# A change to a kernel

A Trainium2 kernel in Tile for eight cores. Each change is traced through the code before it is run; then its result is given, and at the end why.

## The inputs

From the reference program:

~~~python
kernel_name = 'mk_conv_seq_d1_conv_nchw128_1b53e5'
~~~

The reference program's inputs, by name, type and shape, before any split over the cores:

~~~text
x: bfloat16 [16, 128, 64, 64]
L0_conv_fc1_w: bfloat16 [256, 128]
L0_conv_fc1_b: bfloat16 [256]
L0_conv_dw_w: bfloat16 [256, 1, 3, 3]
L0_conv_dw_b: bfloat16 [256]
L0_conv_in_proj_w: bfloat16 [512, 256]
L0_conv_in_proj_b: bfloat16 [512]
L0_conv_x_proj_w: bfloat16 [2, 48, 256]
L0_conv_dt_proj_w: bfloat16 [2, 256, 16]
L0_conv_dt_proj_b: bfloat16 [2, 256]
L0_conv_A_log: bfloat16 [2, 256, 16]
L0_conv_Ds: bfloat16 [2, 256]
L0_conv_out_norm_w: bfloat16 [256]
L0_conv_out_norm_b: bfloat16 [256]
L0_conv_out_proj_w: bfloat16 [256, 256]
L0_conv_out_proj_b: bfloat16 [256]
L0_conv_norm_w: bfloat16 [256]
L0_conv_norm_b: bfloat16 [256]
L0_conv_fc2_w: bfloat16 [128, 256]
L0_conv_fc2_b: bfloat16 [128]
~~~

## The kernel

This version passes the check below.

~~~python
from contextlib import ExitStack
import concourse.bass as bass
import concourse.tile as tile
from concourse import mybir
from concourse.masks import make_identity
F32 = mybir.dt.float32
BF = mybir.dt.bfloat16
A = mybir.AluOpType
ACT = mybir.ActivationFunctionType
AX = mybir.AxisListType
TC = 128
NT = 32
NU = 16
CH = 512
GC = 16
NG = 128 // GC
def input_shard_spec():
    return {"x": (("core_a", "core_b", "hbm"), None, None, None)}
def kernel(tc, ins, outs):
    nc = tc.nc
    P = 128
    w = {k[len("L0_conv_"):]: v for k, v in ins.items() if k.startswith("L0_conv_")}
    x = ins["x"]
    out_v = outs[0].rearrange("(r b) c h w -> b c r (h w)", b=2)
    with ExitStack() as es:
        es.enter_context(nc.allow_non_contiguous_dma(reason="small parameter loads"))
        es.enter_context(nc.allow_low_precision(reason="bf16 activations"))
        pool = lambda name, bufs, space=None: es.enter_context(
            tc.tile_pool(name=name, bufs=bufs, **({"space": space} if space else {})))
        cst = pool("cst", 1)
        wk = pool("wk", 2)
        mn = pool("mn", 2)
        dr = pool("dr", 1, bass.MemoryType.DRAM)
        psA = pool("psA", 2, bass.MemoryType.PSUM)
        psY = pool("psY", 1, bass.MemoryType.PSUM)
        psF = pool("psF", 3, bass.MemoryType.PSUM)
        def ps():
            return psF.tile([P, CH], F32, name="psf")
        def big(name, shape=(P, 2, CH)):
            return wk.tile(list(shape), BF, name=name, tag="big", bufs=8)
        def small(name, shape=(P, CH)):
            return wk.tile(list(shape), BF, name=name, tag="small", bufs=4)
        uD = [dr.tile([8, P, TC], BF, name=f"uD{t}") for t in range(NT)]
        dtD = [dr.tile([8, P, TC], BF, name=f"dtD{t}") for t in range(NT)]
        bcD = [dr.tile([4, 2, 16, TC], BF, name=f"bcD{t}") for t in range(NT)]
        yD = [dr.tile([P, 8, TC], BF, name=f"yD{t}") for t in range(NU)]
        xiD = [dr.tile([P, 2, CH], BF, name=f"xiD{f}") for f in range(NU)]
        zD = [dr.tile([P, 2, CH], BF, name=f"zD{f}") for f in range(NU)]
        live = {}
        def a_load(f):
            xt = big("xt", (P, 2, 2, 256))
            rows = []
            for sl, lb in ((0, f), (1, NT - 1 - f)):
                r0, r1 = max(0, 2 * lb - 1), min(64, 2 * lb + 3)
                rows.append((r0 - (2 * lb - 1), r1 - r0))
                nc.sync.dma_start(out=xt[:, sl, :, 0:(r1 - r0) * 64],
                                  in_=x[:, :, r0:r1, :].rearrange("b c h w -> c b (h w)"))
            live["xt", f] = (xt, rows)
        s1 = small("s1", (P, 2, P))
        nc.scalar.dma_start(out=s1[:], in_=w["fc1_w"][:, :].rearrange("(h p) c -> p h c", p=P))
        a_load(0)
        ident = cst.tile([P, P], BF, name="ident")
        make_identity(nc, ident[:])
        vecs = [("dw_w", 18), ("fc1_b", 2), ("dw_b", 2), ("in_proj_b", 4), ("dt_proj_b", 4), ("out_norm_w", 2),
                ("out_norm_b", 2), ("out_proj_b", 2), ("norm_w", 2), ("norm_b", 2), ("fc2_b", 1), ("Ds", 4)]
        nv = sum(n for _, n in vecs)
        n1 = sum(n for _, n in vecs[:5])
        vb = cst.tile([P, nv], BF, name="vb")
        vf = cst.tile([P, nv], F32, name="vf")
        col = {}
        o = 0
        for name, n in vecs:
            col[name] = o
            o += n
        def load_vecs(part):
            for i, (name, n) in enumerate(part):
                o = col[name]
                if name == "dw_w":
                    nc.sync.dma_start(out=vb[:, o:o + n].rearrange("p (h t) -> p h t", h=2),
                                      in_=w["dw_w"][:, :, :, :].rearrange("(h p) o y x -> p h (o y x)", p=P))
                    continue
                src = w[name][:].rearrange("(h p) -> p h", p=P) if len(w[name].shape) == 1 else \
                    w[name][:, :].rearrange("k (h p) -> p (k h)", p=P)
                nc.sync.dma_start(out=vb[:, o:o + n], in_=src)
        load_vecs(vecs[:5])
        nc.vector.tensor_copy(vf[:, 0:n1], vb[:, 0:n1])
        def vec(name, i=0):
            return vf[:, col[name] + i:col[name] + i + 1]
        def transposed(dst, src_ap, rows, copy=nc.scalar.copy):
            p0 = ps()
            nc.tensor.matmul(p0[:, 0:rows], src_ap, ident[0:rows, 0:rows], start=True, stop=True)
            copy(dst, p0[:, 0:rows])
        stg = big("stg", (P, 4, 256))
        nc.sync.dma_start(out=stg[:], in_=w["in_proj_w"][:, :].rearrange("(h p) c -> p h c", p=P))
        s2 = small("s2", (48, 2, 256))
        nc.sync.dma_start(out=s2[:], in_=w["x_proj_w"][:, :, :].rearrange("k d c -> d k c"))
        s3 = small("s3", (P, 2, 2, 16))
        nc.sync.dma_start(out=s3[:], in_=w["dt_proj_w"][:, :, :].rearrange("k (h p) r -> p k h r", p=P))
        al = small("al", (P, P))
        for s in range(8):
            k, h = s // 4, s % 2
            nc.sync.dma_start(out=al[s * 16:(s + 1) * 16, :],
                              in_=w["A_log"][k, h * P:(h + 1) * P, :].rearrange("(c g) n -> c (g n)", g=8))
        pads = [cst.tile([P, 2, 2, 2, 4, 66], BF, name=f"pad{i}") for i in range(1)]
        for t in pads:
            nc.vector.memset(t[:], 0.0)
        fc1T = cst.tile([P, 256], BF, name="fc1T")
        for h in range(2):
            transposed(fc1T[:, h * P:(h + 1) * P], s1[:, h, :], P, nc.vector.tensor_copy)
        diag = cst.tile([P, 2, 9, P], BF, name="diag")
        for h in range(2):
            for t in range(9):
                i = col["dw_w"] + h * 9 + t
                nc.vector.tensor_scalar(diag[:, h, t, :], ident[:], vf[:, i:i + 1], None, A.mult)
        def a_fc1(f, sl):
            pad = pads[0]
            xt, rows = live["xt", f]
            d0, nr = rows[sl]
            for h in range(2):
                p0 = ps()
                pv = p0[:, 0:2 * nr * 64]
                nc.tensor.matmul(pv, fc1T[:, h * P:(h + 1) * P], xt[:, sl, :, 0:nr * 64], start=True, stop=True)
                if d0 > 0:
                    nc.vector.memset(pad[:, h, sl, :, 0:d0, :], 0.0)
                if d0 + nr < 4:
                    nc.vector.memset(pad[:, h, sl, :, d0 + nr:4, :], 0.0)
                if nr == 4:
                    nc.scalar.activation(pad[:, h, sl, :, :, 1:65].rearrange("p b r c -> p (b r) c"),
                                         pv.rearrange("p (r c) -> p r c", c=64), ACT.Identity, bias=vec("fc1_b", h))
                else:
                    for b in range(2):
                        nc.scalar.activation(pad[:, h, sl, b, d0:d0 + nr, 1:65],
                                             pv.rearrange("p (b r c) -> p b r c", b=2, c=64)[:, b],
                                             ACT.Identity, bias=vec("fc1_b", h))
        def a_conv(f):
            pad = pads[0]
            banks = live["conv", f] = []
            for h in range(2):
                p0 = ps()
                for t in range(9):
                    dy, dx = t // 3, t % 3
                    nc.tensor.matmul(p0[:], diag[:, h, t, :],
                                     pad[:, h, :, :, dy:dy + 2, dx:dx + 64].rearrange("p s b r c -> p (s b) r c"),
                                     start=t == 0, stop=t == 8)
                banks.append(p0)
        def a_silu(f):
            h2 = live["h2", f] = big("h2")
            for h, p0 in enumerate(live.pop(("conv", f))):
                nc.scalar.activation(h2[:, h, :], p0[:], ACT.Silu, bias=vec("dw_b", h))
        def b_in(f):
            h2 = live["h2", f]
            xi = live["xi", f] = big("xi")
            zz = big("zz")
            for o in range(4):
                p0 = ps()
                for ci in range(2):
                    nc.tensor.matmul(p0[:], inT[:, ci, o * P:(o + 1) * P], h2[:, ci, :], start=ci == 0, stop=ci == 1)
                nc.scalar.activation((xi if o < 2 else zz)[:, o % 2, :], p0[:], ACT.Silu, bias=vec("in_proj_b", o))
            nc.sync.dma_start(out=xiD[f][:], in_=xi[:])
            nc.sync.dma_start(out=zD[f][:], in_=zz[:])
        def rev(k, ap):
            return ap if k == 0 else ap[:, ::-1]
        def b_xp(f, k):
            xi = live["xi", f]
            p0 = ps()
            for ci in range(2):
                nc.tensor.matmul(p0[:], xpT[:, k, ci, :], rev(k, xi[:, ci, :]), start=ci == 0, stop=ci == 1)
            dbl = live["dbl", f, k] = small("dbl")
            nc.scalar.copy(dbl[:], p0[:])
            for sl, t in ((0, f), (1, NT - 1 - f)):
                nc.sync.dma_start(out=bcD[t][k * 2:k * 2 + 2].rearrange("b a n t -> (a n) b t"),
                                  in_=dbl[16:48, sl * 2 * TC:(sl + 1) * 2 * TC].rearrange("p (b t) -> p b t", b=2))
        def c_dt(f):
            xi = live["xi", f]
            du = wk.tile([P, 2, 2, 8, TC], BF, name="du", tag="huge", bufs=1)
            dt, ut = du[:, 0], du[:, 1]
            for k in range(2):
                dbl = live["dbl", f, k]
                for h in range(2):
                    p1 = ps()
                    nc.tensor.matmul(p1[:], dtT[:, k, h, :], dbl[:], start=True, stop=True)
                    sv = lambda t: t[:, :, k * 4:k * 4 + 4, :].rearrange("p s (b h) t -> p s b h t", h=2)[:, :, :, h, :]
                    nc.scalar.activation(sv(dt), p1[:].rearrange("p (s b t) -> p s b t", s=2, b=2), ACT.Softplus,
                                         bias=vec("dt_proj_b", k * 2 + h))
                    nc.vector.tensor_tensor(sv(ut), sv(dt), rev(k, xi[:, h, :]).rearrange("p (s b t) -> p s b t", s=2, b=2), A.mult)
            nc.sync.dma_start(out=dtD[f][:, :, :].rearrange("s c t -> c s t"), in_=dt[:, 0, :, :])
            live["du", f] = (dt, ut)
        def c_store(f):
            dt, ut = live.pop(("du", f))
            g = NT - 1 - f
            for dst, src in ((uD[f], ut[:, 0, :, :]), (dtD[g], dt[:, 1, :, :]), (uD[g], ut[:, 1, :, :])):
                nc.sync.dma_start(out=dst[:, :, :].rearrange("s c t -> c s t"), in_=src)
        a_fc1(0, 0)
        a_fc1(0, 1)
        a_conv(0)
        a_silu(0)
        inT = cst.tile([P, 2, 512], BF, name="inT", tag="inT")
        for o in range(4):
            for ci in range(2):
                transposed(inT[:, ci, o * P:(o + 1) * P], stg[:, o, ci * P:(ci + 1) * P], P,
                           nc.scalar.copy if ci else nc.vector.tensor_copy)
        b_in(0)
        xpT = cst.tile([P, 2, 2, P], BF, name="xpT")
        nc.gpsimd.memset(xpT[:], 0.0)
        for k in range(2):
            for ci in range(2):
                transposed(xpT[:, k, ci, 0:48], s2[:, k, ci * P:(ci + 1) * P], 48, nc.vector.tensor_copy)
        dtT = cst.tile([P, 2, 2, P], BF, name="dtT")
        nc.gpsimd.memset(dtT[:], 0.0)
        for k in range(2):
            for h in range(2):
                p0 = ps()
                nc.tensor.matmul(p0[0:16, 0:P], s3[:, k, h, :], ident[:], start=True, stop=True)
                nc.vector.tensor_copy(dtT[0:16, k, h, :], p0[0:16, 0:P])
        b_xp(0, 0)
        b_xp(0, 1)
        c_dt(0)
        c_store(0)
        an = wk.tile([P, 8, 16], BF, name="an", bufs=1)
        nc.scalar.activation(an[:].rearrange("p g n -> p (g n)"), al[:], ACT.Exp)
        wa = cst.tile([P, 8, 16, 8, 16], BF, name="wa")
        mask = mn.tile([P, 16, 8, 16], BF, name="mask", tag="ub", bufs=4)
        nc.vector.tensor_scalar(mask[:], ident[:].rearrange("p (s c) -> p c s", c=16).unsqueeze(3).broadcast_to([P, 16, 8, 16]),
                                -1.0, None, A.mult)
        for g in range(8):
            nc.vector.tensor_tensor(wa[:, g, :, :, :], mask[:],
                                    an[:, g, :].unsqueeze(1).unsqueeze(1).broadcast_to([P, 16, 8, 16]), A.mult)
        aT = [cst.tile([P, GC, TC + 1], F32, name=f"aT{i}") for i in range(3)]
        for t in aT:
            nc.gpsimd.memset(t[:, :, 0:1], 0.0)
        cX = [cst.tile([P, 8, TC], BF, name=f"cX{i}") for i in range(2)]
        for t in cX:
            nc.gpsimd.memset(t[:], 0.0)
        HB = [cst.tile([P, P * (TC + 1 + i)], BF, name=f"H{i}") for i in range(2)]
        H = [h[:, 0:P * (TC + 1)].rearrange("p (c t) -> p c t", c=P) for h in HB]
        HL = [HB[1][:, i * P * 65:(i + 1) * P * 65].rearrange("p (c t) -> p c t", c=P) for i in range(2)]
        chunk = {}
        def load_chunk(t):
            dtm = mn.tile([P, 8, TC], BF, name="dtm")
            nc.sync.dma_start(out=dtm[:], in_=dtD[t][:, :, :].rearrange("s (c g) t -> (s c) g t", g=8))
            bp = mn.tile([P, TC], BF, name="bp")
            for s in range(4):
                nc.sync.dma_start(out=bp[s * 32:s * 32 + 32, :],
                                  in_=bcD[t][s, 0, :, :].rearrange("n t -> (n t)").unsqueeze(0).broadcast_to([2, 16 * TC]))
            chunk[t] = (dtm, bp)
        def load_cx(t):
            for s in range(8):
                nc.sync.dma_start(out=cX[t % 2][s * 16:(s + 1) * 16, s, :], in_=bcD[t][s // 2, 1, :, :])
        ubs = {}
        def load_ub(i):
            t, g = divmod(i, NG)
            if t > NT:
                return
            t = min(t, NT - 1)
            ub = ubs[i] = mn.tile([P, GC, TC], BF, name="ub", bufs=4)
            nc.sync.dma_start(
                out=ub[:].rearrange("p c t -> p (c t)"),
                in_=uD[t][:, g * GC:(g + 1) * GC, :].rearrange("s c t -> s (c t)").unsqueeze(1).broadcast_to([8, 16, GC * TC]))
        def group(t, g):
            hc, hp = H[t % 2], H[(t + 1) % 2]
            dtm, bp = chunk[t]
            i = t * NG + g
            ub, at = ubs.pop(i), aT[i % 3]
            for hf in range(2):
                pa = psA.tile([P, 8, TC], F32, name="pa")
                for cg in range(8):
                    nc.tensor.matmul(pa[:, cg, :], wa[:, cg, 2 * g + hf, :, :].rearrange("p s n -> p (s n)"),
                                     dtm[:, cg, :], start=True, stop=True)
                nc.scalar.activation(at[:, hf * 8:hf * 8 + 8, 1:TC + 1], pa[:], ACT.Exp)
            bt = mn.tile([P, GC, TC + 1], BF, name="bt", bufs=3)
            if t == 0:
                nc.gpsimd.memset(bt[:, :, 0:1], 0.0)
            else:
                nc.scalar.copy(bt[:, :, 0:1], hp[:, g * GC:(g + 1) * GC, TC:TC + 1])
            (nc.vector if t == 0 and g < 2 else nc.gpsimd).tensor_tensor(bt[:, :, 1:TC + 1], ub[:], bp[:].unsqueeze(1).broadcast_to([P, GC, TC]), A.mult)
            nc.vector.tensor_tensor_scan(hc[:, g * GC:(g + 1) * GC, :].rearrange("p c t -> p (c t)"),
                                         at[:].rearrange("p c t -> p (c t)"), bt[:].rearrange("p c t -> p (c t)"),
                                         0.0, A.mult, A.add)
            load_ub(i + 3)
        def group_half(g, hf):
            t = NT - 1
            dtm, bp = chunk[t]
            i = (t + hf) * NG + g
            ub = ubs.pop(i)
            at = aT[i % 3][:].rearrange("p c t -> p (c t)")[:, 0:GC * 65]
            atv = at.rearrange("p (c t) -> p c t", c=GC)
            nc.gpsimd.memset(atv[:, :, 0:1], 0.0)
            pa = psA.tile([P, GC, 64], F32, name="pa")
            for c in range(GC):
                nc.tensor.matmul(pa[:, c, :], wa[:, c % 8, 2 * g + c // 8, :, :].rearrange("p s n -> p (s n)"),
                                 dtm[:, c % 8, hf * 64:hf * 64 + 64], start=True, stop=True)
            nc.scalar.activation(atv[:, :, 1:65], pa[:], ACT.Exp)
            bt = mn.tile([P, GC, TC + 1], BF, name="bt", bufs=3)
            bt = bt[:].rearrange("p c t -> p (c t)")[:, 0:GC * 65]
            btv = bt.rearrange("p (c t) -> p c t", c=GC)
            nc.scalar.copy(btv[:, :, 0:1], H[0][:, g * GC:(g + 1) * GC, TC:TC + 1] if hf == 0 else
                           HL[0][:, g * GC:(g + 1) * GC, 64:65])
            nc.gpsimd.tensor_tensor(btv[:, :, 1:65], ub[:, :, hf * 64:hf * 64 + 64],
                                    bp[:, hf * 64:hf * 64 + 64].unsqueeze(1).broadcast_to([P, GC, 64]), A.mult)
            nc.vector.tensor_tensor_scan(HL[hf][:, g * GC:(g + 1) * GC, :].rearrange("p c t -> p (c t)"), at, bt, 0.0, A.mult, A.add)
            load_ub(i + 3)
        yts = {}
        def contract(t, hf, i0, i1):
            if i0 == 0:
                yts["p"] = psY.tile([P, 64, 8], F32, name="yp")
            yp, cx = yts["p"], cX[t % 2]
            hc, o = (HL[hf], 1) if t == NT - 1 else (H[t % 2], 1 + hf * 64)
            for i in range(i0, i1):
                n = min(8, 64 - i)
                nc.tensor.matmul(yp[:, i:i + n, :], hc[:, :, o + i],
                                 cx[:, :, hf * 64 + i:hf * 64 + i + n].rearrange("p s t -> p t s"), start=True, stop=True)
        def evac(t, hf):
            if hf == 0:
                yts[t] = mn.tile([P, 8, TC], BF, name="yt", bufs=2)
            yt, yp = yts[t], yts["p"]
            nc.scalar.copy(yt[:, 0:4, hf * 64:hf * 64 + 64], yp[:, :, 0:4].rearrange("p t s -> p s t"))
            o = 64 - hf * 64
            nc.scalar.copy(yt[:, 4:8, o:o + 64][:, :, ::-1], yp[:, :, 4:8].rearrange("p t s -> p s t"))
            if hf == 1 and t < NU:
                nc.sync.dma_start(out=yD[t][:], in_=yt[:])
        ones = cst.tile([P, P], BF, name="ones")
        opbc = cst.tile([P, 2], F32, name="opbc")
        f2W = cst.tile([P, 2, P], BF, name="f2W")
        bfin = cst.tile([P, 1], F32, name="bfin")
        eps = cst.tile([P, 1], F32, name="eps")
        cd = cst.tile([P, P], BF, name="cd")
        co = cst.tile([P, P], BF, name="co")
        ld = cst.tile([P, 2, 2, P], BF, name="ld")
        def back_constants_0():
            load_vecs(vecs[5:])
        def back_constants_1():
            nc.vector.tensor_copy(vf[:, n1:], vb[:, n1:])
            nc.vector.memset(ones[:], 1.0 / 256)
            nc.vector.memset(co[:], -1.0 / 256)
            nc.vector.memset(eps[:], 1e-6)
            nc.vector.tensor_tensor(cd[:], ident[:], ones[:], A.subtract)
            dsum = wk.tile([P, 2], F32, name="dsum")
            ds = col["Ds"]
            nc.vector.tensor_tensor(dsum[:], vf[:, ds:ds + 2], vf[:, ds + 2:ds + 4], A.add)
            for ci in range(2):
                for o in range(2):
                    nc.vector.tensor_scalar(ld[:, ci, o, :], (cd if ci == o else co)[:], dsum[:, ci:ci + 1], None, A.mult)
        def back_constants_2():
            opWB = cst.tile([P, 2, 2, 256], BF, name="opWB", tag="inT")
            opW, opB = live["opWB"] = opWB[:, 0], opWB[:, 1]
            s4 = big("s4", (P, 2, 256))
            nc.sync.dma_start(out=s4[:], in_=w["out_proj_w"][:, :].rearrange("(h p) c -> p h c", p=P))
            for ci in range(2):
                p0 = ps()
                for o in range(2):
                    nc.tensor.matmul(p0[:, o * P:(o + 1) * P], s4[:, o, ci * P:(ci + 1) * P], ident[:], start=True, stop=True)
                mu = wk.tile([P, 1], F32, name="mu")
                nc.vector.tensor_reduce(mu[:], p0[:, 0:256], AX.X, A.add)
                nc.vector.tensor_scalar(mu[:], mu[:], 1.0 / 256, None, A.mult)
                nc.vector.tensor_scalar(opW[:, ci, :], p0[:, 0:256], mu[:], vec("out_norm_w", ci), A.subtract, A.mult)
                nc.vector.tensor_scalar(opB[:, ci, :], p0[:, 0:256], mu[:], vec("out_norm_b", ci), A.subtract, A.mult)
            p0 = ps()
            ob = col["out_proj_b"]
            for h in range(2):
                nc.tensor.matmul(p0[:, 0:1], ones[:], vb[:, ob + h:ob + h + 1], start=h == 0, stop=h == 1)
            mu = wk.tile([P, 1], F32, name="mu")
            nc.vector.tensor_copy(mu[:], p0[:, 0:1])
            nc.vector.tensor_scalar(opbc[:], vf[:, ob:ob + 2], mu[:], None, A.subtract)
            s5 = small("s5", (P, 256))
            nc.sync.dma_start(out=s5[:], in_=w["fc2_w"][:, :])
            f2T = live["f2T"] = small("f2T", (P, 2, P))
            for ci in range(2):
                p0 = ps()
                nc.tensor.matmul(p0[:, 0:P], s5[:, ci * P:(ci + 1) * P], ident[:], start=True, stop=True)
                nc.vector.tensor_copy(f2T[:, ci, :], p0[:, 0:P])
                nc.vector.tensor_scalar(f2W[:, ci, :], p0[:, 0:P], vec("norm_w", ci), None, A.mult)
        def back_constants_3():
            f2T = live["f2T"]
            p0 = ps()
            nb = col["norm_b"]
            for ci in range(2):
                nc.tensor.matmul(p0[:, 0:1], f2T[:, ci, :], vb[:, nb + ci:nb + ci + 1], start=ci == 0, stop=ci == 1)
            nc.vector.tensor_tensor(bfin[:], vec("fc2_b"), p0[:, 0:1], A.add)
        bk = {}
        def rstds(sqs):
            banks, rs = [], []
            for sq in sqs:
                p0 = ps()
                for h in range(2):
                    nc.tensor.matmul(p0[:], ones[:], sq[:, h, :], start=h == 0, stop=h == 1)
                banks.append(p0)
            for p0 in banks:
                nc.scalar.activation(p0[:], p0[:], ACT.Ln, bias=eps[:])
            for p0 in banks:
                r = small("rs")
                nc.scalar.activation(r[:], p0[:], ACT.Exp, scale=-0.5)
                rs.append(r[:].unsqueeze(1).broadcast_to([P, 2, CH]))
            return rs
        def back_load(t):
            f = NT - 1 - t
            yo, xi, zz = big("yo", (P, 8, TC)), big("xi2"), big("zz2")
            nc.sync.dma_start(out=yo[:], in_=yD[f][:])
            nc.sync.dma_start(out=xi[:], in_=xiD[f][:])
            nc.sync.dma_start(out=zz[:], in_=zD[f][:])
            xr = small("xr")
            for sl, lb in ((0, f), (1, t)):
                nc.sync.dma_start(out=xr[:].rearrange("p (s b t) -> p s b t", s=2, b=2)[:, sl],
                                  in_=x[:, :, 2 * lb:2 * lb + 2, :].rearrange("b c h w -> c b (h w)"))
            bk[t] = dict(yo=yo, xi=xi, zz=zz, xr=xr)
        def back_centre(t):
            d = bk[t]
            yt, yo, xi = yts.pop(t), d["yo"], d["xi"]
            sq = d["sq"] = big("sq")
            yc = d["yc"] = big("yc")
            for o in range(2):
                p0 = ps()
                for sl in range(2):
                    n = 0
                    pv = p0[:, sl * 256:sl * 256 + 256]
                    y0, y1 = (yo, yt) if sl == 0 else (yt, yo)
                    for ci in range(2):
                        cw = (cd if ci == o else co)[:]
                        k0 = y0[:, 0:4, :].rearrange("p (b h) t -> p b h t", h=2)[:, :, ci, :]
                        k1 = y1[:, 4:8, :].rearrange("p (b h) t -> p b h t", h=2)[:, ::-1, ci, :]
                        for wt, src in ((cw, k0), (cw, k1), (ld[:, ci, o, :], xi[:, ci, sl * 256:sl * 256 + 256])):
                            nc.tensor.matmul(pv, wt, src, start=n == 0, stop=n == 5)
                            n += 1
                nc.scalar.activation(sq[:, o, :], p0[:], ACT.Square)
                nc.scalar.copy(yc[:, o, :], p0[:])
        def back_norms(t, u):
            d, e = bk.get(t), bk.get(u)
            rs = rstds(([d["sq"]] if d else []) + ([e["sq2"]] if e else []))
            if e:
                nc.vector.tensor_tensor(e["vv"][:], e["vv"][:], rs[-1], A.mult)
            if d:
                yc, zz = d["yc"], d["zz"]
                nc.vector.tensor_tensor(yc[:], yc[:], rs[0], A.mult)
                nc.vector.tensor_tensor(yc[:], yc[:], zz[:], A.mult)
        def back_out(t):
            d = bk[t]
            yc, zz = d["yc"], d["zz"]
            opW, opB = live["opWB"]
            vv = d["vv"] = big("vv")
            sq2 = d["sq2"] = big("sq2")
            for o in range(2):
                p0 = ps()
                for i, (wt, src) in enumerate(((opB, zz), (opW, yc))):
                    for ci in range(2):
                        nc.tensor.matmul(p0[:], wt[:, ci, o * P:(o + 1) * P], src[:, ci, :], start=i + ci == 0, stop=i + ci == 2)
                nc.scalar.activation(sq2[:, o, :], p0[:], ACT.Square, bias=opbc[:, o:o + 1])
                nc.scalar.activation(vv[:, o, :], p0[:], ACT.Identity, bias=opbc[:, o:o + 1])
        def back_fin(t):
            d = bk.pop(t)
            f = NT - 1 - t
            p0 = ps()
            nc.tensor.matmul(p0[:], ident[:], d["xr"][:], start=True, stop=False)
            for ci in range(2):
                nc.tensor.matmul(p0[:], f2W[:, ci, :], d["vv"][:, ci, :], start=False, stop=ci == 1)
            last = t >= NT - 2
            for hf in range(2 if last else 1):
                n = 256 if last else CH
                lo = hf * n
                mine = small("mine", (P, n))
                nc.scalar.activation(mine[:], p0[:, lo:lo + n], ACT.Identity, bias=bfin[:])
                every = mn.tile([P, 8, n], BF, name="every", tag="ub", bufs=4) if last else \
                    wk.tile([P, 8, n], BF, name="every", tag="huge", bufs=1)
                with tc.collective(replica_groups=[list(range(8))], shared_outs=[every[:]], sems=1) as cc:
                    (recv,) = cc.sems
                    cc.remote_dma_broadcast_einops(every[:], mine[:], remote_sem=recv, repeat="R p f -> S p R f")
                    cc.wait_inc(recv, 16, acquire=[every[:]])
                for sl, lb in ((0, f), (1, t)):
                    for b in range(2):
                        o = (sl * 2 + b) * TC - lo
                        if 0 <= o < n:
                            nc.sync.dma_start(out=out_v[b, :, :, lb * TC:(lb + 1) * TC], in_=every[:, :, o:o + TC])
        def ln_warm():
            r = wk.tile([P, 1], F32, name="warm", bufs=1)
            nc.scalar.activation(r[:], eps[:], ACT.Ln)
        plan = {}
        def at(t, g, fn, *args):
            plan.setdefault((t, g), []).append((fn, args))
        for t, g, fn, *args in (
                (0, 0, a_silu, 1), (0, 0, b_in, 1), (0, 0, a_load, 3), (0, 1, b_xp, 1, 0), (0, 2, b_xp, 1, 1),
                (0, 2, a_fc1, 2, 0), (0, 3, a_fc1, 2, 1), (0, 4, a_conv, 2), (0, 3, c_dt, 1), (0, 3, load_chunk, 1), (0, 4, c_store, 1), (0, 5, a_silu, 2),
                (0, 5, a_fc1, 3, 0), (0, 6, a_fc1, 3, 1), (0, 7, a_conv, 3)):
            at(t, g, fn, *args)
        for t in range(1, NU):
            if t + 2 < NU:
                at(t, 0, a_silu, t + 2)
            if t + 1 < NU:
                at(t, 0, b_in, t + 1)
                at(t, 1, b_xp, t + 1, 0)
                at(t, 2, b_xp, t + 1, 1)
                at(t, 3, c_dt, t + 1)
                at(t, 3, load_chunk, t + 1)
                at(t, 4, c_store, t + 1)
            if t + 3 < NU:
                at(t, 1, a_load, t + 3)
                at(t, 4, a_fc1, t + 3, 0)
                at(t, 5, a_fc1, t + 3, 1)
                at(t, 7, a_conv, t + 3)
        for t in range(NT):
            if NU <= t + 1 < NT:
                at(t, 5, load_chunk, t + 1)
            at(t, 4, load_cx, t)
            if t < NT - 2:
                for g in range(8):
                    hf, j = divmod(g, 4)
                    if j < 3:
                        at(t + 1, g, contract, t, hf, (0, 22, 43)[j], (22, 43, 64)[j])
                    else:
                        at(t + 1, g, evac, t, hf)
            if NU <= t < NT - 2:
                at(t + 1, 6, back_load, t)
                at(t + 2, 0, back_centre, t)
                at(t + 2, 1, back_norms, t, t - 1)
                at(t + 2, 6 - (t == NT - 3), back_out, t)
                at(t + 3, 6, back_fin, t) if t < NT - 3 else None
        T1, T2, T3 = NT - 1, NT - 2, NT - 3
        for t, g, fn, *args in (
                (T1, 0, contract, T2, 0, 0, 32), (T1, 1, contract, T2, 0, 32, 64), (T1, 2, evac, T2, 0),
                (T1, 2, contract, T2, 1, 0, 32), (T1, 2, back_load, T2), (T1, 3, contract, T2, 1, 32, 64), (T1, 4, evac, T2, 1),
                (T1, 5, back_centre, T2), (T1, 6, back_norms, T2, T3), (T1, 7, contract, T1, 0, 0, 64), (T1, 7, back_load, T1),
                (NT, 0, evac, T1, 0), (NT, 0, back_fin, T3), (NT, 0, ln_warm), (NT, 0, contract, T1, 1, 0, 64), (NT, 0, evac, T1, 1),
                (NT, 0, back_out, T2), (NT, 1, back_centre, T1), (NT, 1, back_norms, T1, T2), (NT, 1, ln_warm),
                (NT, 1, back_fin, T2), (NT, 1, back_out, T1), (NT, 2, back_norms, NT, T1), (NT, 2, back_fin, T1)):
            at(t, g, fn, *args)
        at(12, 3, back_constants_0)
        at(14, 3, back_constants_1)
        at(15, 3, back_constants_2)
        at(16, 3, back_constants_3)
        a_load(1)
        a_fc1(1, 0)
        a_fc1(1, 1)
        a_load(2)
        a_conv(1)
        load_chunk(0)
        load_ub(0)
        load_ub(1)
        load_ub(2)
        E = mybir.EngineType
        with tc.manual_schedule(engines={E.PE, E.Activation, E.DVE, E.Pool}):
            for t in range(NT + 1):
                for g in range(NG):
                    if t < NT - 1:
                        group(t, g)
                    elif t == NT - 1:
                        for k in (2 * g, 2 * g + 1):
                            group_half(k % 8, k // 8)
                    for fn, args in plan.get((t, g), ()):
                        fn(*args)
~~~

## The check

Each version is built for the chip and then run in the instruction-level simulator with its race detector on. The run must end, and the outputs must be finite and agree with the reference within bounds. A version can fail by a data race, a semaphore race, a deadlock, NaN or inf, wrong values, a read of memory that it has not written, or a refusal by the build. The simulator fills memory that was never written with NaN and refuses most reads of bytes that still belong to an earlier tile. Tile gives a tile its slot at its first write; tiles of one tag take their slots in the order in which the code first writes them, while other ready work may be reordered; a deadlock over slots is found when the kernel is built.

## Change 1, to the kernel above

~~~diff
--- before.py
+++ after.py
@@ -106,7 +106,7 @@
             nc.vector.memset(t[:], 0.0)
         fc1T = cst.tile([P, 256], BF, name="fc1T")
         for h in range(2):
-            transposed(fc1T[:, h * P:(h + 1) * P], s1[:, h, :], P, nc.vector.tensor_copy)
+            transposed(fc1T[:, h * P:(h + 1) * P], s1[:, h, :], P)
         diag = cst.tile([P, 2, 9, P], BF, name="diag")
         for h in range(2):
             for t in range(9):
@@ -192,26 +192,27 @@
                 nc.sync.dma_start(out=dst[:, :, :].rearrange("s c t -> c s t"), in_=src)
         a_fc1(0, 0)
         a_fc1(0, 1)
+        inT = cst.tile([P, 2, 512], BF, name="inT", tag="inT")
+        xpT = cst.tile([P, 2, 2, P], BF, name="xpT")
+        nc.gpsimd.memset(xpT[:], 0.0)
+        dtT = cst.tile([P, 2, 2, P], BF, name="dtT")
+        nc.gpsimd.memset(dtT[:], 0.0)
+        pt = psA.tile([P, 8, TC], F32, name="pa")
+        for o in range(4):
+            for ci in range(2):
+                nc.tensor.matmul(pt[:, ci * 4 + o, :], stg[:, o, ci * P:(ci + 1) * P], ident[:], start=True, stop=True)
+        nc.scalar.copy(inT[:, 0, :], pt[:, 0:4, :].rearrange("p o c -> p (o c)"))
+        nc.vector.tensor_copy(inT[:, 1, :], pt[:, 4:8, :].rearrange("p o c -> p (o c)"))
+        pt = psA.tile([P, 8, TC], F32, name="pa")
+        for k in range(2):
+            for i in range(2):
+                nc.tensor.matmul(pt[:, k * 2 + i, 0:48], s2[:, k, i * P:(i + 1) * P], ident[0:48, 0:48], start=True, stop=True)
+                nc.tensor.matmul(pt[0:16, 4 + k * 2 + i, :], s3[:, k, i, :], ident[:], start=True, stop=True)
+        nc.vector.tensor_copy(xpT[:].rearrange("p k c n -> p (k c) n")[:, :, 0:48], pt[:, 0:4, 0:48])
+        nc.vector.tensor_copy(dtT[0:16].rearrange("p k c n -> p (k c) n"), pt[0:16, 4:8, :])
         a_conv(0)
         a_silu(0)
-        inT = cst.tile([P, 2, 512], BF, name="inT", tag="inT")
-        for o in range(4):
-            for ci in range(2):
-                transposed(inT[:, ci, o * P:(o + 1) * P], stg[:, o, ci * P:(ci + 1) * P], P,
-                           nc.scalar.copy if ci else nc.vector.tensor_copy)
         b_in(0)
-        xpT = cst.tile([P, 2, 2, P], BF, name="xpT")
-        nc.gpsimd.memset(xpT[:], 0.0)
-        for k in range(2):
-            for ci in range(2):
-                transposed(xpT[:, k, ci, 0:48], s2[:, k, ci * P:(ci + 1) * P], 48, nc.vector.tensor_copy)
-        dtT = cst.tile([P, 2, 2, P], BF, name="dtT")
-        nc.gpsimd.memset(dtT[:], 0.0)
-        for k in range(2):
-            for h in range(2):
-                p0 = ps()
-                nc.tensor.matmul(p0[0:16, 0:P], s3[:, k, h, :], ident[:], start=True, stop=True)
-                nc.vector.tensor_copy(dtT[0:16, k, h, :], p0[0:16, 0:P])
         b_xp(0, 0)
         b_xp(0, 1)
         c_dt(0)
@@ -402,24 +403,31 @@
                 nc.sync.dma_start(out=xr[:].rearrange("p (s b t) -> p s b t", s=2, b=2)[:, sl],
                                   in_=x[:, :, 2 * lb:2 * lb + 2, :].rearrange("b c h w -> c b (h w)"))
             bk[t] = dict(yo=yo, xi=xi, zz=zz, xr=xr)
-        def back_centre(t):
+        def back_centre(t, part=None):
             d = bk[t]
-            yt, yo, xi = yts.pop(t), d["yo"], d["xi"]
+            yo, xi = d["yo"], d["xi"]
+            yt = yts.pop(t) if part != 0 else None
+            if part != 1:
+                d["pc"] = [psA.tile([P, CH], F32, name="pa") for _ in range(2)] if part == 0 else [ps(), ps()]
+                for o in range(2):
+                    for sl in range(2):
+                        pv = d["pc"][o][:, sl * 256:sl * 256 + 256]
+                        for ci in range(2):
+                            old = yo[:, 0:4, :].rearrange("p (b h) t -> p b h t", h=2)[:, :, ci, :] if sl == 0 else \
+                                yo[:, 4:8, :].rearrange("p (b h) t -> p b h t", h=2)[:, ::-1, ci, :]
+                            nc.tensor.matmul(pv, (cd if ci == o else co)[:], old, start=ci == 0, stop=False)
+                            nc.tensor.matmul(pv, ld[:, ci, o, :], xi[:, ci, sl * 256:sl * 256 + 256], start=False, stop=False)
+            if part == 0:
+                return
             sq = d["sq"] = big("sq")
             yc = d["yc"] = big("yc")
             for o in range(2):
-                p0 = ps()
+                p0 = d["pc"][o]
                 for sl in range(2):
-                    n = 0
-                    pv = p0[:, sl * 256:sl * 256 + 256]
-                    y0, y1 = (yo, yt) if sl == 0 else (yt, yo)
                     for ci in range(2):
-                        cw = (cd if ci == o else co)[:]
-                        k0 = y0[:, 0:4, :].rearrange("p (b h) t -> p b h t", h=2)[:, :, ci, :]
-                        k1 = y1[:, 4:8, :].rearrange("p (b h) t -> p b h t", h=2)[:, ::-1, ci, :]
-                        for wt, src in ((cw, k0), (cw, k1), (ld[:, ci, o, :], xi[:, ci, sl * 256:sl * 256 + 256])):
-                            nc.tensor.matmul(pv, wt, src, start=n == 0, stop=n == 5)
-                            n += 1
+                        new = yt[:, 4:8, :].rearrange("p (b h) t -> p b h t", h=2)[:, ::-1, ci, :] if sl == 0 else \
+                            yt[:, 0:4, :].rearrange("p (b h) t -> p b h t", h=2)[:, :, ci, :]
+                        nc.tensor.matmul(p0[:, sl * 256:sl * 256 + 256], (cd if ci == o else co)[:], new, start=False, stop=ci == 1)
                 nc.scalar.activation(sq[:, o, :], p0[:], ACT.Square)
                 nc.scalar.copy(yc[:, o, :], p0[:])
         def back_norms(t, u):
@@ -475,9 +483,9 @@
         def at(t, g, fn, *args):
             plan.setdefault((t, g), []).append((fn, args))
         for t, g, fn, *args in (
-                (0, 0, a_silu, 1), (0, 0, b_in, 1), (0, 0, a_load, 3), (0, 1, b_xp, 1, 0), (0, 2, b_xp, 1, 1),
-                (0, 2, a_fc1, 2, 0), (0, 3, a_fc1, 2, 1), (0, 4, a_conv, 2), (0, 3, c_dt, 1), (0, 3, load_chunk, 1), (0, 4, c_store, 1), (0, 5, a_silu, 2),
-                (0, 5, a_fc1, 3, 0), (0, 6, a_fc1, 3, 1), (0, 7, a_conv, 3)):
+                (0, 0, a_load, 3), (0, 2, a_silu, 1), (0, 2, b_in, 1), (0, 2, a_fc1, 2, 0), (0, 3, a_fc1, 2, 1), (0, 3, b_xp, 1, 0),
+                (0, 3, b_xp, 1, 1), (0, 4, c_dt, 1), (0, 4, load_chunk, 1), (0, 4, a_conv, 2), (0, 5, c_store, 1),
+                (0, 6, a_silu, 2), (0, 6, a_fc1, 3, 0), (0, 6, a_fc1, 3, 1), (0, 7, a_conv, 3)):
             at(t, g, fn, *args)
         for t in range(1, NU):
             if t + 2 < NU:
@@ -516,9 +524,10 @@
                 (T1, 0, contract, T2, 0, 0, 32), (T1, 1, contract, T2, 0, 32, 64), (T1, 2, evac, T2, 0),
                 (T1, 2, contract, T2, 1, 0, 32), (T1, 2, back_load, T2), (T1, 3, contract, T2, 1, 32, 64), (T1, 4, evac, T2, 1),
                 (T1, 5, back_centre, T2), (T1, 6, back_norms, T2, T3), (T1, 7, contract, T1, 0, 0, 64), (T1, 7, back_load, T1),
-                (NT, 0, evac, T1, 0), (NT, 0, back_fin, T3), (NT, 0, ln_warm), (NT, 0, contract, T1, 1, 0, 64), (NT, 0, evac, T1, 1),
-                (NT, 0, back_out, T2), (NT, 1, back_centre, T1), (NT, 1, back_norms, T1, T2), (NT, 1, ln_warm),
-                (NT, 1, back_fin, T2), (NT, 1, back_out, T1), (NT, 2, back_norms, NT, T1), (NT, 2, back_fin, T1)):
+                (NT, 0, back_fin, T3), (NT, 0, evac, T1, 0), (NT, 0, back_out, T2), (NT, 0, back_centre, T1, 0),
+                (NT, 0, back_norms, None, T2), (NT, 0, ln_warm), (NT, 0, contract, T1, 1, 0, 64), (NT, 0, evac, T1, 1),
+                (NT, 1, back_centre, T1, 1), (NT, 1, back_fin, T2), (NT, 1, back_norms, T1, None), (NT, 1, ln_warm),
+                (NT, 1, back_out, T1), (NT, 2, back_norms, None, T1), (NT, 2, back_fin, T1)):
             at(t, g, fn, *args)
         at(12, 3, back_constants_0)
         at(14, 3, back_constants_1)
~~~

### Trace

1. The hunks, in order.
 - fc1T: its two transposes now evacuate through the default `copy=nc.scalar.copy`. Touches psF, s1, fc1T.
 - Start: inT, xpT and dtT are built earlier, through two `psA` tiles named "pa" of [P, 8, 128] F32 (4 KiB, two banks each), instead of one `ps()` per transpose.
 - `back_centre(t, part=None)`: old matmuls (yo, xi) are issued first for both halves `sl`, new ones (yt) afterwards. Part 0 takes two [P, 512] F32 "pa" tiles, otherwise two `ps()` banks.
 - Plan for t=0: a_silu/b_in of 1 move to g=2, b_xp to g=3, c_dt and load_chunk to g=4, c_store from g=4 to g=5, a_silu(2) to g=6.
 - Tail plan: back_centre(T1) is split, and back_norms is called with None.

2. fc1T. `copy(dst, p0[:, 0:rows])` on ScalarE reads PSUM and writes SBUF bf16, and both are allowed. The readers in `a_fc1` come after it under the same name. Closed by the unchanged `dst`.

3. Early transposes, legality and banks. `pt[:, ci * 4 + o, :]` is 512 bytes, so indices 0..3 fill the first bank and 4..7 the second. No matmul output crosses a bank. Every matmul has `start=True, stop=True` and nothing accumulates, so the clearing of bits over a bank does no harm, since data stays. First trip: o=0, ci=0 gives `stg[:, 0, 0:128]` as lhsT [128,128], output index 0. Last trip: o=3, ci=1 gives index 7. The copy `pt[:, 0:4, :]` as (o c) is 512 columns into `inT[:, 0, :]`, so column o*128+c agrees with the old `inT[:, ci, o * P:(o + 1) * P]`.
 The second tile: `pt[:, k * 2 + i, 0:48]` is s2 [48,128] against ident[0:48,0:48], output [128,48]; `pt[0:16, 4 + k * 2 + i, :]` is s3 [128,16] against ident, output [16,128]. The copies read only `pt[:, 0:4, 0:48]` and `pt[0:16, 4:8, :]`, all of which was written. The zeros in the rest of xpT and dtT come from the gpsimd memsets, on SBUF, placed before the copies. Could a ScalarE copy and a VectorE copy meet in one bank? The first reads bank one, the second bank two. Closed by the indices 0:4 and 4:8.

4. PSUM space. psA holds 2 x 4 KiB = 4 banks, psY 1, psF 3, eight in all. The smaller "pa" tiles share the same tag, whose slot stays 4 KiB. Unchanged total.

5. psF and big slots at t=0. `a_conv(1)` holds two of three psF banks from before the loop until `a_silu(1)`, now at (0,2). Does anything between need two more? group(0,0..2) uses only psA, and a_load(3) uses none. `a_conv(2)` at (0,4) holds two until (0,6), and (0,5) has only c_store. No shortage. Big first writes: xt0, stg, h2_0, xi0, zz0, xt1, xt2, xt3 make eight; h2_1, xi1 and zz1 then need xt0, stg and h2_0, all finished with by the start code. Closed.

6. The pad buffer: `a_fc1(2, 0)` at (0,2) overwrites the pad after `a_conv(1)`, and `a_fc1(3, 0)` at (0,6) after `a_conv(2)` at (0,4). Those are ordinary write-after-read pairs in code order.

7. The moved DRAM accesses. Is every DRAM tile written before its first read?
 - bcD[1]: b_xp(1, 0) and b_xp(1, 1) at (0,3), load_chunk(1) at (0,4). Good.
 - dtD[1]: c_dt(1) stores `dtD[f]` at (0,4), and load_chunk(1) follows in the same list. Good.
 - uD[1]: its writer is `for dst, src in ((uD[f], ut[:, 0, :, :]), ...` in c_store(1), now at (0,5). Its reader is `load_ub(i + 3)` at the end of `group`, with `i = t * NG + g` and NG = 8. For group(0,4), i+3 = 7, divmod(7, 8) = (0, 7), which reads uD[0], written by c_store(0) at the start. For group(0,5), i+3 = 8, divmod(8, 8) = (1, 0), which reads `uD[1][:, 0:16, :]`.
 The loop runs `group(t, g)` first and only then `for fn, args in plan.get((t, g), ())`. So group(0,5) issues the load of uD[1] before c_store(1) of (0,5) is even traced. The former place, (0,4), came one trip earlier, just in time.

8. Is there another writer of uD[1]? c_store(f) writes uD[f] and uD[31-f]; f=0 gives 0 and 31, and f=30 never occurs, as f stays below 16. So there is none. Could dependency tracking delay the load until c_store? The dependency comes from accesses in code order: a read before a write yields a write-after-read edge, which makes the store wait for the load, the wrong way round for this. The read meets a DRAM tile that nothing has written. For later t, c_store(t+1) stays at (t,4), before group(t,5) loads ub 8(t+1). Only t=0 fails.

9. back_centre accumulation. For a given o, the first loop issues sl=0: `start=ci == 0` at ci=0, then three matmuls with start=False, none with stop. Then sl=1 begins with start=True in the same bank `d["pc"][o]`, columns 256..511. The Trainium skill's PSUM page says such a first matmul clears the written-bits of the whole 2 KiB bank on the quadrants written, and that a later non-first matmul overwrites where the bit is clear. So do the sl=0 columns keep their old sum? Their bits are clear when `new` at sl=0, ci=0 arrives with start=False, so it overwrites; ci=1 then adds. The yo and xi terms of sl=0 are lost. In the former order sl=0 was complete before sl=1 started. This hits every back_centre, part None included, from (18,0) on: a second real fault.

10. Tail. `back_norms(None, T2)` gives d = None through `bk.get(None)`, and rs has one entry, rs[-1]. `back_norms(T1, None)` gives e = None and rs[0]. back_centre(T1, 0) needs yo and xi, loaded at (T1,7); yD[0] was stored long before. yts[T1] is set at evac(T1, 0) and popped at (NT,1) in part 1, after evac(T1, 1). The two "pa" tiles are taken after the last group_half. Closed.

11. Weighing. Two faults stand. The bank-clearing one hits the back half. The uD[1] load at trip (0,5) comes first, is certain on every schedule, and concerns memory with no earlier write at all; NaN in the scan would only be its consequence. The forecast is a failure through a read of unwritten memory.

Verdict before the run: it reads memory that it has not written, or goes out of bounds (chance of passing: 2 in 100).

### Result

The version produced NaN or inf.

~~~text
concourse.bass_interp.WorkerFailure: Worker process crashed during simulation: 1 (exit code 1), 2 (exit code 1), 3 (exit code 1), 4 (exit code 1), 5 (exit code 1), 6 (exit code 1), 7 (exit code 1), 8 (exit code 1)
Worker 1 raised bass_rust.NonfiniteError: uD1_115 has 262144 nan elements, 100%
(The other workers' errors are in this exception's `raised`, and on stderr.)
~~~

## Trying a fix

Step 7 found it: uD1_115 is uD[1], read by load_ub(8) before c_store(1); its broadcast covers 128 x 2048 = 262144 elements, all NaN. c_store(1) must precede group(0, 5). Step 9's bank clearing is mended too, with one full-width opening matmul per bank.

~~~diff
--- before.py
+++ after.py
@@ -411,4 +411,5 @@
                 d["pc"] = [psA.tile([P, CH], F32, name="pa") for _ in range(2)] if part == 0 else [ps(), ps()]
                 for o in range(2):
+                    nc.tensor.matmul(d["pc"][o][:], ld[:, 0, o, :], xi[:, 0, :], start=True, stop=False)
                     for sl in range(2):
                         pv = d["pc"][o][:, sl * 256:sl * 256 + 256]
@@ -416,6 +417,5 @@
                             old = yo[:, 0:4, :].rearrange("p (b h) t -> p b h t", h=2)[:, :, ci, :] if sl == 0 else \
                                 yo[:, 4:8, :].rearrange("p (b h) t -> p b h t", h=2)[:, ::-1, ci, :]
-                            nc.tensor.matmul(pv, (cd if ci == o else co)[:], old, start=ci == 0, stop=False)
-                            nc.tensor.matmul(pv, ld[:, ci, o, :], xi[:, ci, sl * 256:sl * 256 + 256], start=False, stop=False)
+                            nc.tensor.matmul(pv, (cd if ci == o else co)[:], old, start=False, stop=False)
             if part == 0:
                 return
@@ -428,5 +428,6 @@
                         new = yt[:, 4:8, :].rearrange("p (b h) t -> p b h t", h=2)[:, ::-1, ci, :] if sl == 0 else \
                             yt[:, 0:4, :].rearrange("p (b h) t -> p b h t", h=2)[:, :, ci, :]
-                        nc.tensor.matmul(p0[:, sl * 256:sl * 256 + 256], (cd if ci == o else co)[:], new, start=False, stop=ci == 1)
+                        nc.tensor.matmul(p0[:, sl * 256:sl * 256 + 256], (cd if ci == o else co)[:], new, start=False, stop=False)
+                nc.tensor.matmul(p0[:], ld[:, 1, o, :], xi[:, 1, :], start=False, stop=True)
                 nc.scalar.activation(sq[:, o, :], p0[:], ACT.Square)
                 nc.scalar.copy(yc[:, o, :], p0[:])
@@ -485,5 +486,5 @@
         for t, g, fn, *args in (
                 (0, 0, a_load, 3), (0, 2, a_silu, 1), (0, 2, b_in, 1), (0, 2, a_fc1, 2, 0), (0, 3, a_fc1, 2, 1), (0, 3, b_xp, 1, 0),
-                (0, 3, b_xp, 1, 1), (0, 4, c_dt, 1), (0, 4, load_chunk, 1), (0, 4, a_conv, 2), (0, 5, c_store, 1),
+                (0, 3, b_xp, 1, 1), (0, 4, c_dt, 1), (0, 4, load_chunk, 1), (0, 4, a_conv, 2), (0, 4, c_store, 1),
                 (0, 6, a_silu, 2), (0, 6, a_fc1, 3, 0), (0, 6, a_fc1, 3, 1), (0, 7, a_conv, 3)):
             at(t, g, fn, *args)
~~~

c_store(1) now follows c_dt(1) at (0, 4), ahead of load_ub(8). Each bank gets one start over 512 columns, then only additions, and one full-width stop, so no half loses its sum. The xi tile lives into part 1, where vv, sq2, yo, xi, zz, sq and yc make seven of eight big slots. A further fault in the reordered tail, hidden until now, is the remaining risk. Chance of passing: 86 in 100.

The patched version passed the check.

The pass confirms that uD[1] is stored before `load_ub(8)`. The accumulation hunks cure step 9's fault by the code, but no run tested them alone, and the patched version was not run on a chip. The full-width `ld[:, 1, o, :]` matmul now follows the `new` ones, one per bank, so `back_centre(T1, 0)` no longer issues what were four half-width matmuls in change 1. By the PSUM rules it could also stay in the first loop, since only the start must come first in the bank. The count of seven big tiles is two too high for part 1: `sq2` of T2 has its last read in `back_norms(None, T2)` at `(NT, 0)`, and `yo` in `back_centre(T1, 0)`, so five are still in use there.

## Why change 1 failed

The rule deciding the case is code order: Tile orders a read and a write of the same bytes as the code writes them, so a read ahead of its only write waits for nothing, and the store waits for the read. In the passing kernel `c_store, 1` at `(0, 4)` ran one trip before that read.

A chip is harmed too (not run): the load would bring in whatever HBM held for 16 channels of each of the eight slices of chunk 1.

The trace in hindsight. The forecast named the right fault, though the run reported it as NaN and not as a read of unwritten memory. The read it named is the one reported, and step 7 decided it, with its i+3 = 8 and `uD[1][:, 0:16, :]`.

Step 11 speaks of NaN only in the scan, as a consequence. The message names the DRAM source itself, so the check met the NaN before any scan could use it.

The results settle the order in step 7. They do not settle step 9: the failing run reported the NaN of chunk 1, and the patched version mends both places at once. That step rests on the PSUM page of the Trainium skill.

To carry over. When a plan moves a store to a later trip, compute the first prefetch that reads its destination, here `load_ub(i + 3)` crossing into the next chunk, and check whether the loop body runs before or after that trip's plan entries.
